# A change to a kernel

A Trainium2 kernel in raw Bass. Each change is traced through the code before it is run; then its result is given, and at the end why.

## The kernel

This version passes the check below. Parts that the changes do not touch are left out, as marked.

~~~python
from contextlib import ExitStack
import concourse.bass as bass
from concourse import mybir
ALU = mybir.AluOpType
ACT = mybir.ActivationFunctionType
AX_X = mybir.AxisListType.X
F32 = mybir.dt.float32
F32R = mybir.dt.float32r
U32 = mybir.dt.uint32
P = 128
TOP_K = 2
MOE_SCALE = 1.0 / 12
LORA_SCALE = 32.0 / 16
GATE, UP = 0, 1
S2, S3, S4, S1, A11, A22, A12 = range(7)
B11, B21, B22, T1, T2, T3, T4 = range(7)
A21, B12 = S1, T1
BLOCKS_A = [[A11, A12], [A21, A22]]
BLOCKS_B = [[B11, B12], [B21, B22]]
PRODUCTS = [(0, A11, B11, True), (2, S1, T1, True), (3, S3, T3, True), (1, S2, T2, True),
            (0, A12, B21, False), (2, S4, B22, False), (3, A22, T4, False)]
NP = len(PRODUCTS)
BANKS = [0, 2, 3, 1]
def cond_resid_kernel(nc, x, cond, skill_gate, skill_up, skill_down, shared_gate, shared_up,
                      shared_down, w_base, b_base, lora_a, lora_b, out):
    B, S, H = x.shape
    E, _, I = skill_gate.shape
    R = lora_a.shape[1]
    HC = H // P
    IC = I // P
    PAIRS = IC // 2
    PW = 2 * P
    TT = S // P
    K = TOP_K * IC
    Q = B // 2
    NU = Q * PAIRS
# ... lines 37 to 39 left out
    CONST_STEP = 3
    BW_STEP = 5
    COEF_STEP = 13
    FOLD_STEP = 9
    W_EFF_STEP = 12
    X_STEP = 8
    SEVEN = [3, 5, 7]
    NS = len(SEVEN)
    HS = S // 2
    with ExitStack() as ctx:
        def sb(name, shape, dt=F32):
            return ctx.enter_context(nc.sbuf_tensor(name, shape, dt))
        def psum(name):
            return ctx.enter_context(nc.psum_tensor(name, [P, 512], F32))
        def sem(name):
            return ctx.enter_context(nc.semaphore(name))
        wide = sb("wide", [P, PAIRS, 2 * 2 * NP * P], F32R)
        sh_dn = sb("sh_dn", [P, 2 * PAIRS * 2 * H], F32R)
        xc = [sb(f"xc{n}", [P, 2 * NP * S], F32R) for n in range(2)]
        inner_s = [sb(f"inner_{n}", [P, 4, S], F32R) for n in ("hi", "lo")]
        raw01 = sb("raw01", [P, 2, 6 * PW])
        xbuf = sb("xbuf", [P, 12 * PW])
        post = sb("post", [P, 11 * S])
        stage = sb("stage", [P, 2, HC * S])
        b_t = sb("b_t", [P, H])
        w_id = sb("w_id", [P, HC * H])
        w_eff = sb("w_eff", [P, HC * H])
        bias = sb("bias", [P, H])
        bias_t = sb("bias_t", [P, HC])
        ident = sb("ident", [P, P])
        logits = sb("logits", [P, B, E])
        top = sb("top", [P, B, 8])
        top_e = sb("top_e", [P, B, 8], U32)
        shifted = sb("shifted", [P, B, 8])
        expd = sb("expd", [P, B, 8])
        total = sb("total", [P, B])
        rtotal = sb("rtotal", [P, B])
        prob = sb("prob", [P, B, TOP_K])
        psumk = sb("psumk", [P, B])
        rpsumk = sb("rpsumk", [P, B])
        wk = sb("wk", [P, B, TOP_K])
        wk_rest = sb("wk_rest", [P, B, TOP_K])
        lora_w = sb("lora_w", [P, B])
        coef = sb("coef", [P, B, 3])
        coef_now = sb("coef_now", [P, 2, 3])
        table = sb("table", [P, 1])
        ring = [psum(f"ps_ring{i}") for i in range(4)]
        acc = [[psum(f"ps_acc{b}{m}") for m in range(HC)] for b in range(2)]
        ps_acc = acc[0]
        ps_misc = acc[1]
        last_bank = [acc[1][0], acc[1][1], ring[0], ring[1]]
        xt_dram = nc.dram_tensor("xt_scratch", [B, P, HC * S], F32, kind="Internal").ap()
        sh_dram = nc.dram_tensor("sh_scratch", [B, P, HC * S], F32, kind="Internal").ap()
        LO = 2 * NP * P
        def left(j, hl, part, n):
            at = hl * LO + (part * NP + n) * P
            return wide[:, j, at:at + P]
        def lefts(j, hl, parts, n0, n1):
            v = wide[:, j, hl * LO:(hl + 1) * LO].rearrange("p (g n c) -> p g n c", g=2, n=NP)
            return v[:, parts, n0:n1, :]
        def left_c(hl, part, c):
            at = hl * LO + (part * NP + S1 + 2 * c) * P
            return wide[:, 0, at:at + 2 * P]
        def shared_down_of(hl, j, p, m):
            at = ((hl * PAIRS + j) * 2 + p) * H + m * P
            return sh_dn[:, at:at + P]
        def shared_down_pair(hl, j):
            at = (hl * PAIRS + j) * 2 * H
            return sh_dn[:, at:at + 2 * H]
        def right(q, hl, n):
            at = (hl * NP + n) * S
            return xc[q % 2][:, at:at + S]
        def xt(r, c):
            at = (r * HC + c) * S
            return xbuf[:, at:at + S]
        x_nat = xbuf[:, 4 * S:6 * S].rearrange("p (t h) -> p t h", t=TT)
        x_nat1 = stage[:, 0, :].rearrange("p (t h) -> p t h", t=TT)
        x_blk = xbuf[:, 4 * S:6 * S].rearrange("p (c n) -> p c n", c=HC)
        x_blk1 = stage[:, 0, :].rearrange("p (c n) -> p c n", c=HC)
        t_a, t_b, t_c = stage[:, 0, 0:S], stage[:, 0, S:2 * S], post[:, 2 * S:3 * S]
        s_tmp = stage[:, 1, :].rearrange("p (g n c) -> p g n c", g=2, n=4)
        u1, v57 = (post[:, n * S:(n + 1) * S] for n in range(2))
        g_t = [post[:, (3 + n) * S:(4 + n) * S] for n in range(4)]
        i_t = [post[:, (7 + n) * S:(8 + n) * S] for n in range(4)]
        raw = [raw01[:, 0, :], raw01[:, 1, :], xbuf[:, 0:6 * PW], xbuf[:, 6 * PW:12 * PW]]
        def raw_gu(slot):
            return raw[slot][:, 0:4 * PW]
        def raw_dn(slot):
            return raw[slot][:, 4 * PW:6 * PW]
        def raw4(j):
            return raw[j % 2][:, 0:4 * PW].rearrange("p (g n c) -> p g n c", g=2, n=4)
        def raw_part(slot, part):
            return raw[slot][:, part * 2 * PW:(part + 1) * 2 * PW].rearrange("p (c i) -> p c i", c=HC)
        EX = 6 * PW
        def ex_all(hl, j):
            return wide[:, j, hl * EX:(hl + 1) * EX]
        def ex_gu_all(hl, j):
            return wide[:, j, hl * EX:hl * EX + 4 * PW]
        def ex_dn_all(hl, j):
            return wide[:, j, hl * EX + 4 * PW:(hl + 1) * EX]
        def ex_gu(hl, j, part, c, p):
            at = hl * EX + (part * HC + c) * PW + p * P
            return wide[:, j, at:at + P]
        def ex_dn(hl, j, p, m):
            at = hl * EX + 4 * PW + p * H + m * P
            return wide[:, j, at:at + P]
        def sums_x(hl):
            return xc[1][:, hl * 1024:(hl + 1) * 1024]
        def sums_w(n_s, hl):
            at = 2048 + n_s % 2 * 2048 + hl * 1024
            return xc[1][:, at:at + 1024].rearrange("p (g n c) -> p g n c", g=2, n=4)
        def ex_left(n_s, hl, part, n):
            if n in (S1, S2, S3, S4):
                return sums_w(n_s, hl)[:, part, n, :]
            c, p = {A11: (0, 1), A12: (1, 1), A22: (1, 0)}[n]
            return ex_gu(hl, SEVEN[n_s] % PAIRS, part, c, p)
        def ex_right(par, hl, n):
            if n in (T1, T2, T3, T4):
                return sums_x(hl)[:, (n - T1) * HS:(n - T1 + 1) * HS]
            at = {B11: 0, B21: S, B22: S + HS}[n]
            return x_cur(par, hl)[:, at:at + HS]
        def x_cur(par, hl):
            return xc[0][:, par * 2048 + hl * 1024:par * 2048 + (hl + 1) * 1024]
        a_s = [xc[0][:, 4096 + n * H:4096 + (n + 1) * H] for n in range(2)]
        bw_s = [xc[0][:, 4608 + n * H:4608 + (n + 1) * H] for n in range(2)]
        w_eff_s = [xc[0][:, 5120 + n * 512:5120 + (n + 1) * 512] for n in range(2)]
        x1_s = [sh_dn[:, n * 1024:(n + 1) * 1024].rearrange("p (c s) -> p c s", c=HC) for n in range(2)]
        gelu = [g_t[0], g_t[1]]
# ... lines 168 to 196 left out
        out_landed = sem("out_landed")
        product_done = sem("product_done")
        turned = sem("turned")
        sh_down_done = sem("sh_down_done")
# ... lines 201 to 209 left out
        xt0_in = sem("xt0_in")
        right_hi = sem("right_hi")
        copied = sem("copied")
        sh_gelu = sem("sh_gelu")
# ... lines 214 to 225 left out
        sh_dn_ready = sem("sh_dn_ready")
        right_ready = sem("right_ready")
        xt_in = sem("xt_in")
        u1_done = sem("u1_done")
# ... lines 230 to 233 left out
        routed = sem("routed")
        experts_known = sem("experts_known")
        coef_done = sem("coef_done")
        coef_ready = sem("coef_ready")
        mul_done = sem("mul_done")
        inner_ready = sem("inner_ready")
        weights_ready = sem("weights_ready")
        x_ready = sem("x_ready")
        x1_done = sem("x1_done")
        x1_ready = sem("x1_ready")
        a_ready = sem("a_ready")
        w_turned = sem("w_turned")
        w_id_done = sem("w_id_done")
        b_t_done = sem("b_t_done")
        bw_ready = sem("bw_ready")
        w_eff_done = sem("w_eff_done")
        w_eff_ready = sem("w_eff_ready")
        o_ready = sem("o_ready")
        o_t_done = sem("o_t_done")
        ex_product = sem("ex_product")
        ex_copied = sem("ex_copied")
        ex_v_done = sem("ex_v_done")
        ex_u1_done = sem("ex_u1_done")
        ex_c_done = sem("ex_c_done")
        ex_c22_done = sem("ex_c22_done")
        ex_gelu = sem("ex_gelu")
        ex_mul = sem("ex_mul")
        ex_s1_made = sem("ex_s1_made")
        ex_s_made = sem("ex_s_made")
        ex_s_hi = sem("ex_s_hi")
        ex_t1_made = sem("ex_t1_made")
        ex_t_made = sem("ex_t_made")
        ex_t_hi = sem("ex_t_hi")
        ex_t_ready = sem("ex_t_ready")
        ident_zero = sem("ident_zero")
        ident_ready = sem("ident_ready")
        s1_made = sem("s1_made")
        s_made = sem("s_made")
        t_made = sem("t_made")
        v_done = sem("v_done")
        c22_done = sem("c22_done")
        base_ready = sem("base_ready")
        x_rows = x.rearrange("b (p t) h -> b p t h", t=TT)
        out_rows = out.rearrange("b (p t) h -> b p t h", t=TT)
        sk_gate = skill_gate.rearrange("e (c p) i -> e p c i", p=P)
        sk_up = skill_up.rearrange("e (c p) i -> e p c i", p=P)
        sk_down = skill_down.rearrange("e (j c p) h -> e j p c h", p=P, c=2)
        FIRST = [0, 2, 1, 3]
        FIRST_DONE = [[0, 4, 1, 5], [2, 6, 3, 7]]
        def nth(u, t):
            return 4 * u + (FIRST[t] if u == 0 else t) + 1
        def blocks(u, part, t):
            return (FIRST_DONE[part][t] if u == 0 else 8 * u + 4 * part + t) + 1
        def matrix_no(u, part):
            return 2 * (u - PAIRS) + part
        def products(u, part, n):
            return 8 * PAIRS + NP * matrix_no(u, part) + n + 1
        def rights(q, n):
            return 4 if q == 0 else 4 + NP * (q - 1) + n
        LEFT_BLOCKS = [3, 4, 6, 8]
        LEFT_SUMS = [5, 7, 9, 10]
        LAST_PARTS = [(c, slice(h * S // 2, (h + 1) * S // 2)) for c in range(2) for h in range(2)]
        SPLIT_FIRST = {0: 2, 2: 3, 5: 4, 6: 5, 9: 6, 10: 7, 13: 8}
        SPLIT_LATER = {0: 1, 2: 2, 5: 4, 6: 5, 9: 6, 10: 7, 13: 8}
        SUMS_FIRST = {4: 0, 8: 1, 12: 2}
        SUMS_LATER = {8: 1, 12: 2}
        assert SEVEN == [3, 5, 7]
        PER_ROW = K - 2 * NS
        def whole(b, k):
            return b * PER_ROW + k - 2 * sum(2 * pr < k for pr in SEVEN)
        def seventh(b, k):
            return b * NS + sum(2 * pr < k for pr in SEVEN)
        block = ctx.enter_context(nc.Block())
        @block.sync
        def _(sp):
            sg = shared_gate.rearrange("(c p) i -> p c i", p=P)
            su = shared_up.rearrange("(c p) i -> p c i", p=P)
            sd = shared_down.rearrange("(j c p) h -> j p c h", p=P, c=2)
            def load_gate_up(j, gate_landed, up_landed):
                cols = slice(j * PW, (j + 1) * PW)
                sp.dma_start(raw_part(j % 2, GATE), sg[:, :, cols]).then_inc(gate_landed, 16)
                sp.dma_start(raw_part(j % 2, UP), su[:, :, cols]).then_inc(up_landed, 16)
            def load_down(j):
                sp.dma_start(raw_dn(j % 2).rearrange("p (c h) -> p c h", c=2), sd[j]).then_inc(dn_landed[j], 16)
            def load_routed(b, s, pairs):
                e = sp.value_load(top_e[0:1, b, s:s + 1], min_val=0, max_val=E - 1)
                gate = sk_gate[bass.ds(e, 1)].rearrange("e p c i -> (e p) c i")
                up = sk_up[bass.ds(e, 1)].rearrange("e p c i -> (e p) c i")
                down = sk_down[bass.ds(e, 1)].rearrange("e j p c h -> (e j) p c h")
                for j in pairs:
                    if s > 0:
                        sp.wait_ge(weights_ready, b * (TOP_K * PAIRS) + j + 1)
                    else:
                        sp.wait_ge(weights_ready, b * (TOP_K * PAIRS) - PAIRS + j + 1)
                    fill_slot(j, gate, up, down)
            def fill_slot(j, gate, up, down):
                cols = slice(j * PW, (j + 1) * PW)
                sp.dma_start(raw_part(j, GATE), gate[:, :, cols]).then_inc(raw_landed[j], 16)
                sp.dma_start(raw_part(j, UP), up[:, :, cols]).then_inc(raw_landed[j], 16)
                sp.dma_start(raw_dn(j).rearrange("p (c h) -> p c h", c=2), down[j]).then_inc(raw_landed[j], 16)
            def load_x_blocks(b, blk):
                rows = x[b].rearrange("(a r t) h -> r t a h", r=32, t=TT)
                for c in range(HC):
                    for g in range(4):
                        h0 = c * P + 32 * g
                        sp.dma_start(blk[32 * g:32 * (g + 1), c, :].rearrange("r (t a h) -> r t a h", t=TT, h=32),
                                     rows[:, :, :, h0:h0 + 32]).then_inc(x_landed[b % 2], 16)
            def store_xt(qn, r):
                if qn == 0:
                    sp.wait_ge(xt0_in, 2 * r + 2)
                else:
                    sp.wait_ge(xt_in, 4 * (qn - 1) + 2 * r + 2)
                sp.dma_start(xt_dram[2 * qn + r], xbuf[:, r * 2 * S:(r + 1) * 2 * S]).then_inc(xt_stored[r], 16)
            def store_shared(q):
                sp.wait_ge(acc0_out, 2 * (q + 1))
                sp.dma_start(sh_dram[2 * q], stage[:, 0, :]).then_inc(sh_stored, 16)
                sp.wait_ge(acc1_out, 2 * (q + 1))
                sp.dma_start(sh_dram[2 * q + 1], stage[:, 1, :]).then_inc(sh_stored, 16)
# ... lines 352 to 356 left out
            sp.wait_ge(turned, 2)
            load_x_blocks(2, x_blk)
            load_down(1)
            sp.dma_start(logits[:], cond.partition_broadcast(P)).then_inc(cond_landed, 16)
            store_xt(0, 0)
            store_xt(0, 1)
            sp.wait_ge(left_ready, LEFT_BLOCKS[0])
            sp.wait_ge(s_made, 1)
            sp.wait_ge(sh_dn_ready, 1)
            load_gate_up(2, sh_landed[2], sh_landed[2])
            load_down(2)
            sp.wait_ge(turned, 4)
            load_x_blocks(3, x_blk1)
            sp.dma_start(bias[:], b_base.partition_broadcast(P)).then_inc(layer1_landed, 16)
            with nc.allow_non_contiguous_dma(reason="256 scalars"):
                sp.dma_start(bias_t[:], b_base.rearrange("(c p) -> p c", p=P)).then_inc(layer1_landed, 16)
            with nc.allow_non_contiguous_dma(reason="64 scalars, each to 16 partitions"):
                for e in range(E):
                    sp.dma_start(lora_w[e * R:(e + 1) * R, :],
                                 cond[:, e].partition_broadcast(R)).then_inc(lora_w_landed, 16)
            sp.wait_ge(left_ready, LEFT_BLOCKS[1])
            sp.wait_ge(s_made, 2)
            sp.wait_ge(sh_dn_ready, 2)
            load_gate_up(3, sh_landed[3], sh_landed[3])
            load_down(3)
            def first_expert():
                e = sp.value_load(top_e[0:1, 0, 0:1], min_val=0, max_val=E - 1)
                return (sk_gate[bass.ds(e, 1)].rearrange("e p c i -> (e p) c i"),
                        sk_up[bass.ds(e, 1)].rearrange("e p c i -> (e p) c i"),
                        sk_down[bass.ds(e, 1)].rearrange("e j p c h -> (e j) p c h"))
            for q in range(Q - 1):
                qn = q + 1
                if q > 0:
                    sp.wait_ge(xt_in, 4 * q + 2)
                    load_x_blocks(2 * qn + 1, x_blk)
                store_xt(qn, 0)
                if q > 0:
                    store_shared(q - 1)
                if qn < Q - 1:
                    sp.wait_ge(xt_in, 4 * q + (2 if q == 0 else 4))
                    load_x_blocks(2 * qn + 2, x_blk)
                store_xt(qn, 1)
                if q == 1:
                    sp.wait_ge(experts_known, 1)
                    sp.wait_ge(left_ready, LEFT_SUMS[PAIRS - 1])
                    sp.wait_ge(sh_dn_ready, PAIRS)
                    gate0, up0, down0 = first_expert()
                    for j in range(2):
                        fill_slot(j, gate0, up0, down0)
            sp.wait_ge(right_ready, rights(Q - 1, NP))
            sp.wait_ge(right_hi, rights(Q - 1, NP))
            for r in range(2):
                sp.wait_ge(xt_stored[r], 16 * Q)
            sp.wait_ge(xt_in, 4 * (Q - 1))
            sp.dma_start(xf_first, xt_dram[0]).then_inc(x0_landed, 16)
            gate0, up0, down0 = first_expert()
            for j in range(2, PAIRS):
                if j == PAIRS - 1:
                    sp.wait_ge(x_ready, 1)
                fill_slot(j, gate0, up0, down0)
            store_shared(Q - 2)
            load_routed(0, 1, range(0, 2))
            def store_blocks(b):
                rows = out[b].rearrange("(a r t) h -> r t a h", r=32, t=TT)
                for m in range(HC):
                    sp.wait_ge(o_ready, b * 2 + m + 1)
                    for g in range(4):
                        h0 = m * P + 32 * g
                        sp.dma_start(rows[:, :, :, h0:h0 + 32],
                                     o_blk[32 * g:32 * (g + 1), m, :].rearrange("r (t a h) -> r t a h", t=TT, h=32))\
                            .then_inc(out_landed, 16)
            def row(b, first, last):
                if first:
                    sp.wait_ge(sh_mul, 4 * NU)
                    sp.wait_ge(sh_stored, 16 * (B - 2))
                    sp.dma_start(base, sh_dram[b]).then_inc(base_landed, 16)
                    sp.wait_ge(sh_inner_hi, 4 * NU)
                    sp.wait_ge(sh_inner_ready, 4 * NU)
                    sp.dma_start(xf, xt_dram[b]).then_inc(xf_landed, 16)
                    sp.wait_ge(c_done, 4 * (NU - PAIRS))
                    sp.wait_ge(c22_done, 2 * (NU - PAIRS))
                    sp.dma_start(a_nat, lora_a.rearrange("e r c -> (e r) c")).then_inc(layer1_landed, 16)
                    for c in range(HC):
                        sp.dma_start(b_nat[:, c, :].rearrange("p (e r) -> p e r", e=E),
                                     lora_b[:, c * P:(c + 1) * P, :].rearrange("e p r -> p e r"))\
                            .then_inc(layer1_landed, 16)
                    sp.dma_start(w_nat, w_base.rearrange("(c p) h -> p c h", p=P))\
                        .then_inc(layer1_landed, 16)
                    store_shared(Q - 1)
                else:
                    sp.wait_ge(x1_done, b * 2)
                    sp.wait_ge(sh_stored, 16 * B)
                    sp.dma_start(base, sh_dram[b]).then_inc(base_landed, 16)
                load_routed(b, 1, range(2, PAIRS))
                if not last:
                    sp.wait_ge(base_ready, b + 1)
                    sp.wait_ge(x_ready, b + 1)
                    sp.wait_ge(ex_t_made, b + 1)
                    sp.dma_start(xf, xt_dram[b + 1]).then_inc(xf_landed, 16)
                    load_routed(b + 1, 0, range(0, 1))
                if not first:
                    store_blocks(b - 1)
                if not last:
                    load_routed(b + 1, 0, range(1, PAIRS))
                    load_routed(b + 1, 1, range(0, 2))
# ... lines 462 to 471 left out
        def _(pool):
            G = nc.gpsimd
# ... lines 474 to 477 left out
            def left_sums(j):
                v = raw[j % 2][:, 0:4 * PW].rearrange("p (g c i) -> p g c i", g=2, c=HC)
                a11, a12 = v[:, :, 0, P:PW], v[:, :, 1, P:PW]
                a21, a22 = v[:, :, 0, 0:P], v[:, :, 1, 0:P]
                s1, s2, s3, s4 = (s_tmp[:, :, n, :] for n in (S1, S2, S3, S4))
                G.tensor_tensor(s1, a21, a22, ALU.add).then_inc(s1_made, 1)
                G.tensor_tensor(s3, a11, a21, ALU.subtract)
                pool.wait_ge(s1_made, 2 * j + 1)
                G.tensor_tensor(s2, s1, a11, ALU.subtract).then_inc(s1_made, 1)
                pool.wait_ge(s1_made, 2 * j + 2)
                G.tensor_tensor(s4, a12, s2, ALU.subtract).then_inc(s_made, 1)
# ... lines 489 to 491 left out
            def c22(u, part):
                m = matrix_no(u, part)
                pool.wait_ge(v_done, m + 1)
                pool.wait_ge(u1_done, m + 1)
                if part == GATE:
                    pool.wait_ge(sh_mul, 4 * u)
                else:
                    pool.wait_ge(sh_inner_hi, 4 * u)
                    pool.wait_ge(sh_inner_ready, 4 * u)
                G.tensor_tensor((g_t if part == GATE else i_t)[3], v57, u1, ALU.add).then_inc(c22_done, 1)
            for u in range(NU):
# ... lines 503 to 511 left out
                if qn < Q and j == 2:
                    pool.wait_ge(right_ready, rights(qn, 3))
                    pool.wait_ge(right_hi, rights(qn, 3))
                    pool.wait_ge(t_made, 4 * q + 3)
                    G.tensor_tensor(t_a, xt(0, 1), t_c, ALU.subtract).then_inc(t_made, 1)
                if q > 0:
                    c22(u, UP)
                if qn < Q and j == 1:
                    pool.wait_ge(xt_in, 4 * q + 4)
# ... lines 521 to 528 left out
            def sums_of_x(b):
                pool.wait_ge(xf_landed, b * 16 + 16)
                t1, t2, t3, t4 = (t_tmp[:, n * HS:(n + 1) * HS] for n in range(4))
                b11, b12, b21, b22 = (xf[:, n * HS:(n + 1) * HS] for n in range(4))
                G.tensor_tensor(t1, b12, b11, ALU.subtract).then_inc(ex_t1_made, 1)
                G.tensor_tensor(t3, b22, b12, ALU.subtract)
                pool.wait_ge(ex_t1_made, b * 2 + 1)
                G.tensor_tensor(t2, b22, t1, ALU.subtract).then_inc(ex_t1_made, 1)
                pool.wait_ge(ex_t1_made, b * 2 + 2)
                G.tensor_tensor(t4, b21, t2, ALU.subtract).then_inc(ex_t_made, 1)
# ... lines 539 to 553 left out
            def ex_c22(b, n_s):
                st = b * NS + n_s
                pool.wait_ge(ex_v_done, st + 1)
                pool.wait_ge(ex_u1_done, st + 1)
                for part in (GATE, UP):
                    half = slice(part * HS, (part + 1) * HS)
                    last = G.tensor_tensor(ex_v[:, half], ex_v[:, half], ex_u1[:, half], ALU.add)
                last.then_inc(ex_c22_done, 1)
# ... lines 562 to 588 left out
        def _(pe):
            PASSES = [(0, 0), (0, 1), (1, 0)]
            def product(dst, left_, right_, start, stop, adds=False):
                for n, (a, b) in enumerate(PASSES):
                    last = pe.matmul(dst, left_[a], right_[b], start=start and n == 0,
                                     stop=stop and n == len(PASSES) - 1, skip_group_check=adds)
                return last
            def output(j, part, t, bank):
                for c in range(HC):
                    last = product(ring[bank][:], [left(j, hl, part, BLOCKS_A[t // 2][c]) for hl in range(2)],
                                   [right(0, hl, BLOCKS_B[c][t % 2]) for hl in range(2)], c == 0, c == HC - 1)
                last.then_inc(product_done, 1)
            def first_unit():
                for c in range(HC):
                    pe.wait_ge(left_hi, c + 1)
                    pe.wait_ge(right_hi, c + 1)
                    for i, bank in ((0, 0), (1, 2)):
                        pe.matmul(ring[bank][:], left(0, 0, GATE, BLOCKS_A[i][c]), right(0, 0, BLOCKS_B[c][0]),
                                  start=c == 0, stop=False)
                    pe.wait_ge(left_ready, c + 1)
                    for i, bank in ((0, 0), (1, 2)):
                        pe.matmul(ring[bank][:], left(0, 1, GATE, BLOCKS_A[i][c]), right(0, 0, BLOCKS_B[c][0]),
                                  start=False, stop=False)
                    pe.wait_ge(right_ready, c + 1)
                    for i, bank in ((0, 0), (1, 2)):
                        last = pe.matmul(ring[bank][:], left(0, 0, GATE, BLOCKS_A[i][c]),
                                         right(0, 1, BLOCKS_B[c][0]), start=False, stop=c == HC - 1)
                        if c == HC - 1:
                            last.then_inc(product_done, 1)
                pe.wait_ge(x_landed[1], 16)
                for c in range(HC):
                    turn(acc[1][c], x_nat1, c)
                pe.wait_ge(left_ready, LEFT_BLOCKS[0])
                output(0, UP, 0, 3)
                output(0, UP, 2, 1)
                pe.wait_ge(right_ready, 4)
                pe.wait_ge(sh_gelu, 1)
                output(0, GATE, 1, 0)
                pe.wait_ge(sh_gelu, 2)
                output(0, GATE, 3, 2)
                pe.wait_ge(sh_mul, 1)
                output(0, UP, 1, 3)
                pe.wait_ge(sh_mul, 2)
                output(0, UP, 3, 1)
            def outputs(u, part):
                for t in range(4):
                    if part == GATE and t == 0:
                        pe.wait_ge(left_ready, LEFT_BLOCKS[u])
                    if part == UP:
                        pe.wait_ge(sh_gelu, 4 * u + t + 1)
                    elif u == 1:
                        pe.wait_ge(sh_gelu if t < 2 else sh_mul, 3 + t % 2)
                    else:
                        pe.wait_ge(sh_mul, 4 * (u - 1) + t + 1)
                    output(u, part, t, BANKS[t])
            def matrix(u, part):
# ... lines 645 to 648 left out
                for n, (bank, a, b, opens) in enumerate(PRODUCTS):
                    if j == 0 and part == GATE:
                        pe.wait_ge(right_ready, rights(q, [1, 3, 4, 6, 6, 6, 7][n]))
                    if n == 0:
                        if part == UP:
                            pe.wait_ge(sh_gelu, 4 * u + 1)
                        else:
# ... lines 656 to 670 left out
                    product(ring[bank][:], [left(j, hl, part, a) for hl in range(2)],
                            [right(q, hl, b) for hl in range(2)], opens, True, not opens)\
                        .then_inc(product_done, 1)
            def shared_down_part(u, p):
                q, j = divmod(u, PAIRS)
# ... lines 676 to 689 left out
            def turn(dst, src, c):
                for t in range(TT):
                    last = pe.transpose(dst[:, t * P:(t + 1) * P], src[:, t, c * P:(c + 1) * P], ident[:])
                last.then_inc(turned, 1)
# ... lines 694 to 700 left out
            for u in range(1, NU):
                if u < PAIRS:
                    outputs(u, GATE)
                    shared_down_part(u - 1, 0)
                    outputs(u, UP)
                    shared_down_part(u - 1, 1)
                else:
                    matrix(u, GATE)
                    shared_down_part(u - 1, 0)
                    matrix(u, UP)
                    shared_down_part(u - 1, 1)
            def project(par, k, dst, part):
                j, p = k % IC // 2, k % 2
                for c in range(HC):
                    last = product(dst[:], [ex_gu(hl, j, part, c, p) for hl in range(2)],
                                   [x_cur(par, hl)[:, c * S:(c + 1) * S] for hl in range(2)],
                                   c == 0, c == HC - 1)
                return last
            def seven_products(b, par, k, n_s):
                st = b * NS + n_s
                for n, (bank, a_, b_, opens) in enumerate(PRODUCTS):
# ... lines 722 to 732 left out
                    else:
                        pe.wait_ge(ex_v_done, st + 1)
                    for part in (GATE, UP):
                        last = product(ring[bank][:, part * HS:(part + 1) * HS],
                                       [ex_left(n_s, hl, part, a_) for hl in range(2)],
# ... lines 738 to 740 left out
            def down_chunk(k):
                return 1 - k % 2 if k // 2 in SEVEN else k % 2
            def down(b, k):
                j, p = k % IC // 2, down_chunk(k)
                pe.wait_ge(inner_ready, b * K + k + 1)
                for m in range(HC):
                    last = product(ps_acc[m][:], [ex_dn(hl, j, p, m) for hl in range(2)],
                                   [v[:, k % 4, :] for v in inner_s], k == 0, k == K - 1)
                    if k == K - 1 and m < HC - 1:
                        last.then_inc(sum_done, 1)
                last.then_inc(down_done, 1)
            def fold(b):
                pe.wait_ge(bw_ready, b + 1)
                for c in range(HC):
                    last = product(ps_misc[0][:, c * H:(c + 1) * H],
                                   [v[:, c * P:(c + 1) * P] for v in a_s], [v for v in bw_s], True, True)
                last.then_inc(fold_done, 1)
            def layer1(b):
                pe.wait_ge(x1_ready, b + 1)
                pe.wait_ge(w_eff_ready, b + 1)
                for m in range(HC):
                    for c in range(HC):
                        last = product(ps_misc[m][:], [w[:, c * H + m * P:c * H + (m + 1) * P] for w in w_eff_s],
                                       [v[:, c, :] for v in x1_s], c == 0, c == HC - 1)
                    last.then_inc(l1_done, 1)
            def down_last():
                b = B - 1
                def one(m, k, hl_w, hl_x):
                    return pe.matmul(ps_acc[m][:], ex_dn(hl_w, k % IC // 2, down_chunk(k), m), inner_s[hl_x][:, k % 4, :],
                                     start=False, stop=k == K - 1 and (hl_w, hl_x) == (0, 1))
# ... lines 771 to 783 left out
                def one(t, c, hl_x, hl_w, start, stop):
                    return pe.matmul(last_bank[t][:, 0:H], x1_s[hl_x][:, c, t * P:(t + 1) * P],
                                     w_eff_s[hl_w][:, c * H:(c + 1) * H], start=start, stop=stop)
# ... lines 787 to 804 left out
            def turn_constants():
                pe.wait_ge(layer1_landed, 6 * 16)
                for c in range(HC):
                    for o in range(HC):
                        pe.transpose(ps_misc[0][:, c * H + o * P:c * H + (o + 1) * P],
                                     w_nat[:, o, c * P:(c + 1) * P], ident[:])
                for o in range(HC):
                    last = pe.transpose(ps_misc[1][:, o * P:(o + 1) * P], b_nat[:, o, :], ident[:])
                last.then_inc(turned_w, 1)
            def row(b, par, first):
                pe.wait_ge(x_ready, b + 1)
                for k in range(K):
# ... lines 817 to 842 left out
                    else:
                        pe.wait_ge(c_done, 4 * (NU - PAIRS) - 1 + k)
                    project(par, k, ring[2 + k % 2], UP).then_inc(up_done, 1)
                    if k == 1 and first:
                        shared_down_part(NU - 1, 0)
# ... lines 848 to 876 left out
        def _(act):
            def take_hi(dst, src):
                return nc.scalar.copy(dst, src)
            def gelu_of(dst, src):
                return nc.scalar.activation(dst, src, ACT.Gelu_apprx_tanh)
            def split_left(j):
                act.wait_ge(sh_landed[j], 32)
                take_hi(lefts(j, 0, slice(0, 2), S1, A12 + 1), raw4(j)).then_inc(left_hi, 1)
            def split_sums(j):
                act.wait_ge(s_made, j + 1)
                act.wait_ge(product_done, 8 * (j + 1))
                take_hi(lefts(j, 0, slice(0, 2), S2, S1 + 1), s_tmp).then_inc(left_hi, 1)
            def split_shared_down(j):
                act.wait_ge(dn_landed[j], 16)
                take_hi(shared_down_pair(0, j), raw_dn(j % 2)).then_inc(sh_dn_hi, 1)
            def take_xt(idx, bank):
                act.wait_ge(turned, idx + 1)
                act.wait_ge(right_ready, idx + 1)
                nc.scalar.copy(xt(idx // 2, idx % 2), bank[:]).then_inc(xt0_in, 1)
            def split_right(qn, n, src):
                if qn > 0 and n == B11:
                    if qn > 1:
                        act.wait_ge(product_done, products(PAIRS * (qn - 1) - 1, UP, NP - 1)
                                    if qn > 2 else 8 * PAIRS)
                if qn > 0 and n in (B11, B21, B22):
                    act.wait_ge(xt_in, 4 * (qn - 1) + (1 if n == B11 else 2 if n == B21 else 4))
                take_hi(right(qn, 0, n), src).then_inc(right_hi, 1)
            def split_routed_gu(b, s, j, freed, count):
                act.wait_ge(raw_landed[j], b * (48 * TOP_K) + 48 * (s + 1))
                act.wait_ge(freed, count)
                take_hi(ex_gu_all(0, j), raw_gu(j))
            def split_routed_dn(j):
                take_hi(ex_dn_all(0, j), raw_dn(j)).then_inc(weights_hi, 1)
            def split_routed(b, s, j, freed, count):
                act.wait_ge(raw_landed[j], b * (48 * TOP_K) + 48 * (s + 1))
                act.wait_ge(freed, count)
                take_hi(ex_all(0, j), raw[j]).then_inc(weights_hi, 1)
            act.wait_ge(ident_ready, 1)
            gelu_of(table[:], ident[:, 0:1])
            def inner_part(u, t):
                act.wait_ge(sh_mul, nth(u, t))
                if u > 0 and t % 2 == 0:
                    act.wait_ge(sh_down_done, 2 * (u - 1) + t // 2 + 1)
                take_hi(inner_s[0][:, t, :], i_t[t]).then_inc(sh_inner_hi, 1)
            def gelu_block(u, t, bank):
                act.wait_ge(product_done, blocks(u, GATE, t))
                if u > 0:
                    act.wait_ge(sh_mul, nth(u - 1, t))
                gelu_of(g_t[t], ring[bank][:]).then_inc(sh_gelu, 1)
            def copy_out(u, part):
                m = matrix_no(u, part)
                for n, to, bank in ((0, u1, 0), (1, v57, 2)):
                    act.wait_ge(product_done, products(u, part, n))
                    if n == 0 and m > 0:
                        act.wait_ge(c_done, 2 * m)
                        act.wait_ge(c22_done, m)
                    nc.scalar.copy(to, ring[bank][:]).then_inc(copied, 1)
            def gelu_sums(u):
                m = matrix_no(u, GATE)
                act.wait_ge(product_done, products(u, GATE, 4))
                act.wait_ge(sh_mul, 4 * (u - 1) + 1)
                gelu_of(g_t[0], ring[0][:]).then_inc(sh_gelu, 1)
                for t in range(1, 4):
                    if t < 3:
                        act.wait_ge(c_done, 2 * m + t)
                    else:
                        act.wait_ge(c22_done, m + 1)
                    gelu_of(g_t[t], g_t[t]).then_inc(sh_gelu, 1)
            def acc0_to_stage(q):
                act.wait_ge(sh_down_done, 2 * PAIRS * (q + 1))
                if q < Q - 1:
                    act.wait_ge(right_ready, rights(q + 1, NP))
                else:
                    act.wait_ge(sh_stored, 32 * q)
                for m in range(HC):
                    nc.scalar.copy(stage[:, 0, m * S:(m + 1) * S], acc[0][m][:]).then_inc(acc0_out, 1)
# ... lines 953 to 1036 left out
            def add_bias(b):
                for m in range(HC):
                    act.wait_ge(l1_done, b * 2 + m + 1)
                    nc.scalar.activation(o_t[:, m, :], ps_misc[m][:], ACT.Identity, bias=bias_t[:, m:m + 1])\
                        .then_inc(o_t_done, 1)
            def layer1_hi(b):
                for c in range(HC):
                    act.wait_ge(x1_done, b * 2 + c + 1)
                    take_hi(x1_s[0][:, c, :], x1[:, c * S:(c + 1) * S]).then_inc(x1_hi, 1)
            def split_sums_x(b, first):
                act.wait_ge(ex_t_made, b + 1)
                if first:
                    act.wait_ge(product_done, products(NU - 1, UP, NP - 1))
                else:
                    act.wait_ge(ex_product, b * (NP * NS))
                take_hi(sums_x(0), t_tmp).then_inc(ex_t_hi, 1)
            def split_sums_w(b, n_s):
                st = b * NS + n_s
                act.wait_ge(ex_s_made, st + 1)
                act.wait_ge(ex_product, st * NP)
                take_hi(sums_w(n_s, 0), s_tmp).then_inc(ex_s_hi, 1)
            def ex_copy_out(b, n_s, first):
# ... lines 1059 to 1065 left out
                for n, to, bank in ((0, ex_u1, 0), (1, ex_v, 2)):
                    act.wait_ge(ex_product, st * NP + n + 1)
                    if n == 0:
                        act.wait_ge(ex_mul, 3 * st)
                    nc.scalar.copy(to, ring[bank][:]).then_inc(ex_copied, 1)
            def ex_gelu_of(b, k, n_s):
                st = b * NS + n_s
                act.wait_ge(ex_product, st * NP + 5)
                act.wait_ge(mul_done, whole(b, k))
                gelu_of(gelu[0][:, 0:HS], ring[0][:, 0:HS]).then_inc(ex_gelu, 1)
                act.wait_ge(ex_c_done, 2 * st + 1)
                gelu_of(gelu[0][:, HS:S], ex_c12[:, 0:HS]).then_inc(ex_gelu, 1)
                act.wait_ge(ex_c_done, 2 * st + 2)
                act.wait_ge(ex_c22_done, st + 1)
                gelu_of(gelu[1].rearrange("p (t n) -> p t n", t=2), ex_c2[:, :, 0:HS]).then_inc(ex_gelu, 1)
            def ex_inner_hi(b, k, n_s):
                st = b * NS + n_s
                for i in range(2):
                    act.wait_ge(ex_mul, 3 * st + 2 + i)
                    act.wait_ge(down_done, b * K + k + i - 3)
                    take_hi(inner_s[0][:, k % 4 + i, :], inner[i]).then_inc(inner_hi, 1)
            def row(b, par, first, last):
                split_at = SPLIT_FIRST if first else SPLIT_LATER
                sums_at = SUMS_FIRST if first else SUMS_LATER
                def split_pair(pr):
                    if pr >= 2 * PAIRS:
                        if not last:
                            split_routed(b + 1, 0, pr - 2 * PAIRS, down_done, b * K + 2 * pr - 6)
                    elif pr >= PAIRS:
                        split_routed(b, 1, pr - PAIRS, down_done, b * K + 2 * pr - 6)
                    elif first:
                        split_routed(b, 0, pr, product_done, products(NU - PAIRS + pr, UP, NP - 1))
                    else:
                        split_routed(b, 0, pr, down_done, b * K + 2 * pr - 6)
                for k in range(K):
# ... lines 1101 to 1151 left out
                    if k == X_STEP and not last:
                        act.wait_ge(xf_landed, b * 16 + 32)
                        act.wait_ge(ex_product, b * (NP * NS))
                        take_hi(x_cur(1 - par, 0), xf).then_inc(x_hi, 1)
            row(0, 0, True, False)
# ... lines 1157 to 1164 left out
        def _(dve):
            V = nc.vector
            def take_lo(dst, src, hi):
                return V.tensor_tensor(dst, src, hi.bitcast(F32), ALU.subtract)
            def split_left(j):
                dve.wait_ge(left_hi, LEFT_BLOCKS[j])
                take_lo(lefts(j, 1, slice(0, 2), S1, A12 + 1), raw4(j), lefts(j, 0, slice(0, 2), S1, A12 + 1))\
                    .then_inc(left_ready, 1)
            def split_sums(j):
                dve.wait_ge(left_hi, LEFT_SUMS[j])
                take_lo(lefts(j, 1, slice(0, 2), S2, S1 + 1), s_tmp, lefts(j, 0, slice(0, 2), S2, S1 + 1))\
                    .then_inc(left_ready, 1)
            def split_shared_down(j):
                dve.wait_ge(sh_dn_hi, j + 1)
                take_lo(shared_down_pair(1, j), raw_dn(j % 2), shared_down_pair(0, j)).then_inc(sh_dn_ready, 1)
            def split_right(qn, n, src, done):
                dve.wait_ge(right_hi, done)
                take_lo(right(qn, 1, n), src, right(qn, 0, n)).then_inc(right_ready, 1)
            def turn_x(qn, r):
                dve.wait_ge(x_landed[r], 16 + 128 * qn)
                if qn > 1:
                    dve.wait_ge(right_hi, rights(qn - 1, NP))
                    dve.wait_ge(right_ready, rights(qn - 1, NP))
                dve.wait_ge(xt_stored[r], 16 * qn)
                blk = x_blk1 if qn == 1 and r == 1 else x_blk
                for c in range(HC):
                    V.transpose(xt(r, c), blk[:, c, :]).then_inc(xt_in, 1)
            def split_routed(b, s, j):
                dve.wait_ge(weights_hi, b * (TOP_K * PAIRS) + PAIRS * s + j + 1)
                last = take_lo(ex_all(1, j), raw[j], ex_all(0, j))
                if s * PAIRS + j not in SEVEN:
                    last.then_inc(weights_ready, 1)
            def mul_block(u, t, bank):
                dve.wait_ge(sh_gelu, nth(u, t))
                dve.wait_ge(product_done, blocks(u, UP, t))
                if u > 0:
                    dve.wait_ge(sh_inner_hi, 4 * (u - 1) + t + 1)
                V.tensor_tensor(i_t[t], g_t[t], ring[bank][:], ALU.mult).then_inc(sh_mul, 1)
            def sums(u, part):
                m = matrix_no(u, part)
                dve.wait_ge(product_done, products(u, part, 2))
                dve.wait_ge(copied, 2 * m + 2)
                V.tensor_tensor(v57, ring[3][:], v57, ALU.add).then_inc(v_done, 1)
                dve.wait_ge(product_done, products(u, part, 3))
                V.tensor_tensor(u1, ring[1][:], u1, ALU.add).then_inc(u1_done, 1)
            def off_diagonals(u, part):
                m = matrix_no(u, part)
                dve.wait_ge(u1_done, m + 1)
                for n in range(2):
                    to = (g_t if part == GATE else i_t)[1 + n]
                    dve.wait_ge(product_done, products(u, part, 5 + n))
                    if part == UP:
                        dve.wait_ge(sh_inner_hi, 4 * (u - 1) + 2 + n)
                    V.tensor_tensor(to, ring[2 + n][:], u1, ALU.add).then_inc(c_done, 1)
            def shared_mul(u, t):
                dve.wait_ge(sh_gelu, 4 * u + t + 1)
                m = matrix_no(u, UP)
                if t == 0:
                    dve.wait_ge(product_done, products(u, UP, 4))
                    dve.wait_ge(sh_inner_hi, 4 * (u - 1) + 1)
                    V.tensor_tensor(i_t[0], g_t[0], ring[0][:], ALU.mult).then_inc(sh_mul, 1)
# ... lines 1226 to 1231 left out
            def inner_part(u, t):
                dve.wait_ge(sh_inner_hi, 4 * u + t + 1)
                take_lo(inner_s[1][:, t, :], i_t[t], inner_s[0][:, t, :]).then_inc(sh_inner_ready, 1)
            def acc1_to_stage(q):
                dve.wait_ge(sh_down_done, 2 * PAIRS * (q + 1))
                if q == 0:
                    dve.wait_ge(left_hi, LEFT_SUMS[PAIRS - 1])
                else:
                    dve.wait_ge(sh_stored, 32 * q)
                for m in range(HC):
                    V.tensor_copy(stage[:, 1, m * S:(m + 1) * S], acc[1][m][:]).then_inc(acc1_out, 1)
            def route():
                dve.wait_ge(cond_landed, 16)
                for b in range(B):
                    last = V.max(top[:, b], logits[:, b])
                last.then_inc(routed, 1)
                dve.wait_ge(routed, 1)
                V.tensor_tensor(shifted[:], top[:], top[:, :, 0:1].to_broadcast([P, B, 8]), ALU.subtract)\
                    .then_inc(routed, 1)
                for b in range(B):
                    last = V.max_index(top_e[:, b], top[:, b], logits[:, b])
                last.then_inc(experts_known, 1)
# ... lines 1254 to 1358 left out
            def layer1_constants():
                dve.wait_ge(a_hi, 1)
                take_lo(a_s[1], a_nat, a_s[0]).then_inc(a_ready, 1)
                dve.wait_ge(turned_w, 1)
                V.tensor_copy(b_t[:], ps_misc[1][:, 0:H]).then_inc(b_t_done, 1)
                V.tensor_copy(w_id[:], ps_misc[0][:]).then_inc(w_turned, 1)
                dve.wait_ge(w_turned, 1)
                for c in range(HC):
                    d = w_id[:, c * H + c * P:c * H + (c + 1) * P]
                    V.tensor_tensor(d, d, ident[:], ALU.add).then_inc(w_id_done, 1)
            def layer1_sum(b):
                dve.wait_ge(base_ready, b + 1)
                for m in range(HC):
                    if m < HC - 1:
                        dve.wait_ge(sum_done, b + 1)
                    else:
                        dve.wait_ge(down_done, b * K + K)
                    V.tensor_tensor(x1[:, m * S:(m + 1) * S], ps_acc[m][:], base[:, m * S:(m + 1) * S],
                                    ALU.add).then_inc(x1_done, 1)
            def layer1_lo(b):
                dve.wait_ge(x1_hi, b * 2 + 2)
                take_lo(x1_s[1], x1.rearrange("p (c s) -> p c s", c=HC), x1_s[0]).then_inc(x1_ready, 1)
            def turn_output(b):
                dve.wait_ge(out_landed, b * 128)
                dve.wait_ge(o_t_done, b * 2 + 2)
                V.transpose(stage[:, 0, :], post[:, 0:2 * S]).then_inc(o_ready, 2)
            def split_sums_x(b):
                dve.wait_ge(ex_t_hi, b + 1)
                take_lo(sums_x(1), t_tmp, sums_x(0)).then_inc(ex_t_ready, 1)
            def split_sums_w(b, n_s):
                dve.wait_ge(ex_s_hi, b * NS + n_s + 1)
                take_lo(sums_w(n_s, 1), s_tmp, sums_w(n_s, 0)).then_inc(weights_ready, 1)
            def ex_inner(par, s, to, g, up):
                V.scalar_tensor_tensor(out=to, in0=g, scalar=coef_now[:, par, s:s + 1], in1=up,
                                       op0=ALU.mult, op1=ALU.mult).then_inc(ex_mul, 1)
            def ex_seven(b, par, k, n_s):
                st = b * NS + n_s
                s = k // IC
                dve.wait_ge(ex_product, st * NP + 3)
                dve.wait_ge(ex_copied, 2 * st + 2)
                V.tensor_tensor(ex_v, ring[3][:], ex_v, ALU.add).then_inc(ex_v_done, 1)
                dve.wait_ge(ex_product, st * NP + 4)
                V.tensor_tensor(ex_u1, ring[1][:], ex_u1, ALU.add).then_inc(ex_u1_done, 1)
                dve.wait_ge(ex_gelu, 3 * st + 1)
                dve.wait_ge(inner_ready, b * K + k)
                ex_inner(par, s, inner[0][:, 0:HS], gelu[0][:, 0:HS], ring[0][:, HS:S])
                dve.wait_ge(ex_product, st * NP + 6)
                dve.wait_ge(ex_u1_done, st + 1)
                V.tensor_tensor(ex_c12, ring[2][:], ex_u1, ALU.add).then_inc(ex_c_done, 1)
                dve.wait_ge(ex_product, st * NP + 7)
                V.tensor_tensor(ex_c21, ring[3][:], ex_u1, ALU.add).then_inc(ex_c_done, 1)
                dve.wait_ge(ex_gelu, 3 * st + 2)
# ... lines 1411 to 1423 left out
                def split_pair(pr):
                    if pr < 2 * PAIRS:
                        split_routed(b, pr // PAIRS, pr % PAIRS)
                    elif not last:
                        split_routed(b + 1, 0, pr - 2 * PAIRS)
# ... lines 1429 to 1489 left out
            def last_lo(n):
                c, cols = LAST_PARTS[n]
                dve.wait_ge(x1_hi, (B - 1) * 2 + n + 1)
                take_lo(x1_s[1][:, c, cols], x1[:, c * S:(c + 1) * S][:, cols], x1_s[0][:, c, cols])\
                    .then_inc(x1_ready, 1)
# ... lines 1495 to 1518 left out
_INS = ["x", "cond_8", "L0_cond_skill_gate", "L0_cond_skill_up", "L0_cond_skill_down", "L0_cond_shared_gate",
        "L0_cond_shared_up", "L0_cond_shared_down", "L1_cond_W_base", "L1_cond_b_base", "L1_cond_As",
        "L1_cond_Bs"]
def kernel(**inputs):
# ... lines 1523 to 1528 left out
    for name in _INS:
        a = _np.ascontiguousarray(inputs[name])
        arrays[f"in_{name}_dram"] = a
        args.append(nc.dram_tensor(f"in_{name}_dram", a.shape, _mybir.dt.from_np(a.dtype), kind="ExternalInput").ap())
    shape = inputs["x"].shape
    args.append(nc.dram_tensor("out_0_dram", shape, _mybir.dt.float32, kind="ExternalOutput").ap())
# ... lines 1535 to 1538 left out
~~~

## The check

Each version is built for the chip and then run in the instruction-level simulator with its race detector on. The run must end, and the outputs must be finite and agree with the reference within bounds. A version can fail by a data race, a semaphore race, a deadlock, NaN or inf, wrong values, a read of memory that it has not written, or a refusal by the build. The simulator fills memory that was never written with NaN and refuses most reads of bytes that still belong to an earlier tile.

## Change 1, to the kernel above

~~~diff
--- before.py
+++ after.py
@@ -89,6 +89,7 @@
         ps_misc = acc[1]
         last_bank = [acc[1][0], acc[1][1], ring[0], ring[1]]
         xt_dram = nc.dram_tensor("xt_scratch", [B, P, HC * S], F32, kind="Internal").ap()
+        pr_dram = nc.dram_tensor("pr_scratch", [3, P, 2 * NP * S], F32, kind="Internal").ap()
         sh_dram = nc.dram_tensor("sh_scratch", [B, P, HC * S], F32, kind="Internal").ap()
         LO = 2 * NP * P
         def left(j, hl, part, n):
@@ -273,6 +274,8 @@
         v_done = sem("v_done")
         c22_done = sem("c22_done")
         base_ready = sem("base_ready")
+        sem_t = sem("sem_t")
+        sem_t2 = sem("sem_t2")
         x_rows = x.rearrange("b (p t) h -> b p t h", t=TT)
         out_rows = out.rearrange("b (p t) h -> b p t h", t=TT)
         sk_gate = skill_gate.rearrange("e (c p) i -> e p c i", p=P)
@@ -396,6 +399,12 @@
                     sp.wait_ge(xt_in, 4 * q + (2 if q == 0 else 4))
                     load_x_blocks(2 * qn + 2, x_blk)
                 store_xt(qn, 1)
+                sp.wait_ge(right_ready, rights(qn, NP))
+                sp.wait_ge(right_hi, rights(qn, NP))
+                sp.dma_start(pr_dram[qn - 1], xc[qn % 2][:].bitcast(F32)).then_inc(sem_t, 16)
+                sp.wait_ge(sem_t, 16*qn)
+                sp.dma_start(xc[qn % 2][:].bitcast(F32), pr_dram[qn - 1]).then_inc(sem_t2, 16)
+                sp.wait_ge(sem_t2, 16*qn)
                 if q == 1:
                     sp.wait_ge(experts_known, 1)
                     sp.wait_ge(left_ready, LEFT_SUMS[PAIRS - 1])
~~~

### Trace

1. The hunks, in order:
- `pr_dram` is a new Internal DRAM tensor, [3, P, 2*NP*S] F32. It adds no SBUF.
- `sem_t` and `sem_t2` are two new semaphores.
- In the sync queue's `for q in range(Q - 1)` loop, after `store_xt(qn, 1)`, come waits on `right_ready` and `right_hi`. Then a DMA copies `xc[qn % 2]` to `pr_dram[qn - 1]`, a wait follows, a DMA copies it back into `xc[qn % 2]`, and a last wait follows.

2. Shapes and legality. `xc[n]` is [P, 2*NP*S], and both DMA sides see it as F32 through `bitcast`, so nothing is cast. The slab indices are qn - 1 = 0, 1, up to Q - 2, so 3 slabs fit if Q is at most 4. B comes from the inputs and is not printed. Neither side is PSUM. The outer dimension is 128 partitions, so descriptor counts stay small.

3. Semaphore counts. At qn = 1, `sem_t` gets 16 and the wait is for 16, then `sem_t2` does the same. At qn = 2 both reach 32. Each DMA is followed by a full wait before the next increment of the same semaphore, so two DMAs in flight never mix their counts. The reload reads `pr_dram` only after `sem_t` is complete, which is what the Trainium skill's DMA page asks of a DMA that reads an earlier DMA's output.

4. Is the copy out reading complete data? `rights(1, NP)` = 4 + 0 + 7 = 11, and `rights(2, NP)` = 4 + 7 + 7 = 18. Each `split_right` adds one to `right_hi` (ACT) and one to `right_ready` (DVE), so at 11 all seven hi and all seven lo parts of qn = 1 are in `xc[1]`. Every byte of the source has been written, so nothing uninitialised is read.

5. Could the sync queue now block for ever? For qn = 1 the splits need `xt_in` 4 at most, which needs x rows 2 and 3. Both are issued before the loop. For qn = 2, row 4 is loaded in iteration q = 0 and row 5 at the start of q = 1, before the new waits. `turn_x(2, r)` needs `xt_stored[r]` 32, issued by `store_xt(1, r)` earlier still. `store_shared(q - 1)` also precedes the new waits. Some orders of the splits sit in unprinted lines, but the printed dependencies show no cycle.

6. Who else touches `xc[qn % 2]` during the reload? `right(q, hl, n)` returns `xc[q % 2][:, at:at + S]`, and `matrix(u, part)` on the tensor engine reads it through `[right(q, hl, b) for hl in range(2)]`. At u = 4, q = 1, its printed gate is `pe.wait_ge(right_ready, rights(q, [1, 3, 4, 6, 6, 6, 7][n]))`: 5, 7, 8, 10, 10, 10, 11. The sync queue's gate for the whole-buffer write is `right_ready` 11 and `right_hi` 11, plus its own copy out.

7. Does something order these reads before the write? That would take a sync wait that proves the q = 1 products complete, for example one on `product_done` for `products(7, UP, 6)`. None stands between `store_xt(1, 1)` and the reload. Does something order the reads after the write? That would take a tensor-engine wait on `sem_t2` or on something signalled after the sync queue's wait for it, and the only direct waiter on `sem_t2` is the sync queue. Lines 645 to 648 and 656 to 670 of `matrix` are left out, but they are unchanged and cannot name a semaphore that did not exist before. No later sync signal is visible as a requirement of the matmuls of unit 4.

8. By hand at qn = 1: once `right_ready` is 11, every right-hand gate of u = 4 is open. Matmuls of units 4 and 5 stream B11, T1 and the rest from `xc[1]`, while the reload writes all 2*NP*S columns of that tensor. The rewritten bytes equal the old ones, so values would likely survive, but a read and a write of the same bytes remain unordered. The Trainium skill's overview warns that the engines are independent and that unsynchronised access to the same memory is a real hazard.

9. The same at the other trips. At qn = 2 the reload of `xc[0]` can overlap matmuls of units 8 and 9. The later overwrite of `xc[1]` for qn = 3 by `split_right` waits for `product_done` and `xt_in`, neither of which directly covers the earlier reload.

10. Weighing. Counts, shapes, source data and progress all close. What stays open is the reload into `xc[qn % 2]` against the matmuls' reads of `right(qn, ...)`, in every trip. The race detector should report it first. A refusal of the F32-viewed write feeding F32R matmuls is a smaller possibility that no printed line supports.

Verdict before the run: it fails with a data race (chance of passing: 4 in 100).

### Result

The version failed with a data race.

~~~text
RaceCondition: Single-core race (core 0)
WRITE(xc1) without proper synchronization with prior op READ(xc1) which is PE instruction #336, but this WRITE is only synchronized with PE instructions through #252. The current op is SDMA packets on HWDGE queue of SP (qSPDynamicHW) engines 0,1,2,3,4,5,6,7,8,9,10,11,12,13,14,15 (#54 on engine 0).
Prior Instruction I-1743 :  PE Matmult out=[dt.float32@ps_ring0_set:[[512, 128], [1, 512]]] in=[dt.float32r@xc1_set:[[7168, 128], [1, 512]], dt.float32r@wide_set+3200:[[14336, 128], [1, 128]]] start_tensor_calc=False stop_tensor_calc=True tile_size=(128, 128) tile_position=(0, 0)  update:S[product_done]++1
Current Instruction I-122 :  SP DMACopy wait:S[sem_t]>=16 out=[dt.float32@xc1_set:[[7168, 128], [1, 7168]]] in=[dt.float32@pr_scratch_set:[[7168, 128], [1, 7168]]] queue=qSPDynamicHW mode=Copy oob_is_err=True cce_op=AluOpType.bypass single_packet=False ant_dge_precooked=True  update:S[sem_t2]+=16
~~~

## Why change 1 failed

Another version passed the same check. Against the failing version:

~~~diff
--- before.py
+++ after.py
@@ -402,9 +402,6 @@
                 sp.wait_ge(right_ready, rights(qn, NP))
                 sp.wait_ge(right_hi, rights(qn, NP))
                 sp.dma_start(pr_dram[qn - 1], xc[qn % 2][:].bitcast(F32)).then_inc(sem_t, 16)
-                sp.wait_ge(sem_t, 16*qn)
-                sp.dma_start(xc[qn % 2][:].bitcast(F32), pr_dram[qn - 1]).then_inc(sem_t2, 16)
-                sp.wait_ge(sem_t2, 16*qn)
                 if q == 1:
                     sp.wait_ge(experts_known, 1)
                     sp.wait_ge(left_ready, LEFT_SUMS[PAIRS - 1])
@@ -425,6 +422,10 @@
                 fill_slot(j, gate0, up0, down0)
             store_shared(Q - 2)
             load_routed(0, 1, range(0, 2))
+            sp.wait_ge(sem_t, 48)
+            sp.wait_ge(product_done, products(NU - 1, UP, NP - 1))
+            sp.dma_start(xc[1][:, 6144:7168].bitcast(F32), pr_dram[2][:, 6144:7168]).then_inc(sem_t2, 16)
+            sp.wait_ge(sem_t2, 16)
             def store_blocks(b):
                 rows = out[b].rearrange("(a r t) h -> r t a h", r=32, t=TT)
                 for m in range(HC):
~~~

The message names the reload `sp.dma_start(xc[qn % 2][:].bitcast(F32), pr_dram[qn - 1])`, with wait `sem_t>=16`, so qn = 1 and the target is `xc[1]`, all 7168 columns. The prior reader is a matmul on `ps_ring0` with `wide_set+3200`. 3200 = 1792 + (7 + 4) * 128, which is `left(0, 1, UP, A11)`. Its `start` is false and it updates `product_done`, so it is the last pass of product 0 of `matrix(4, UP)`, reading B11 hi.

The sync queue waits for `right_ready` and `right_hi` 11 and its own copy out. These order the filling of `xc[1]`, but not the products of units 4 to 7. The message says it is synchronised with PE only through #252, while the read is #336. That is the deciding rule.

The repair deletes the reload and both loop waits. It reloads only columns 6144:7168, after `products(NU - 1, UP, NP - 1)`. With `sem_t` 48 giving Q = 4, that is 32 + 7*23 + 7 = 200, the last shared product. The order is real, so this cures the fault. `sums_x` and `sums_w` end at column 6144, so they miss those columns.

On a chip the accesses would also be unordered, which the overview page calls a hazard. The reload rewrites identical bytes, however, so harm is unclear (not run).

The trace in hindsight. The forecast was right. Steps 6 to 8 decided it: PE reads of `right(q, hl, n)` have no `product_done` wait on the sync queue before the reload.

Recounts agree: `rights` 11 and 18, gates 5, 7, 8, 10, 10, 10, 11. Step 9's "neither of which directly covers" leaves out an indirect cover: `xt_in` 9 needs `turn_x(3, 0)`, which waits `xt_stored[0]` 48, and `store_xt(2, 0)` is issued after the `sem_t2` 16 wait.

Step 2's open Q is settled by the repair's 48 (Q = 4). The build doubt of step 10 is settled, since the run reached the reload. Steps 5 and 7 leaned partly on left-out lines; the failing run stopped in the first trip, but the repair keeps the `right_ready` and `right_hi` waits in all three trips and ran to its end, which bears out step 5 for those waits.

To carry over. When a DMA is added that writes back into a live operand buffer, look for a wait on the readers' completion count (here `product_done`) as well as on the producers' counts. Writing back identical bytes does not order the accesses.
